# AdaLN transformer block: latent attention and top-2 routed experts

A Trainium2 kernel in raw Bass, and a series of changes to it. Each change is traced through the code, then its result is given.

The kernel runs in three stages: `prepare` loads and folds weights and projects keys and values, `attend` loops over head pairs, and `experts` projects the attention result, normalises again and applies eight experts with top-two routing. `experts` walks 16 tiles of 128 rows as NB = 4 blocks of BT = 4 tiles, and `turn(b)` runs the experts of block b while it prepares block f = b + 1. Each engine has its own instruction stream inside `nc.Block()`, and only semaphores with counted thresholds order one stream against another. Large products are split into a high and a low F32R part: in `experts` the scalar engine copies the high part, the vector engine subtracts to get the low part, and PE multiplies. The residual stays in `xs`, and SP stores a block once `down_read` has counted all its expert additions.

## The inputs

The reference program's inputs, by name, type and shape:

~~~text
L0_attn_x: float32 [1, 2048, 256]
L0_attn_w_qa: float32 [256, 96]
L0_attn_q_a_norm_w: float32 [96]
L0_attn_w_qb: float32 [96, 3072]
L0_attn_w_kva: float32 [256, 128]
L0_attn_kv_a_norm_w: float32 [64]
L0_attn_w_kvb: float32 [64, 4096]
L0_attn_w_o: float32 [2048, 256]
L0_ffn_w_gate: float32 [256, 8]
L0_ffn_wi_0: float32 [8, 256, 128]
L0_ffn_wi_1: float32 [8, 256, 128]
L0_ffn_wo: float32 [8, 128, 256]
L0_c: float32 [1, 256]
L0_wmod: float32 [256, 1536]
~~~

## The kernel

This version passes the check below. Parts that the changes do not touch are left out, as marked.

~~~python
import math
from contextlib import ExitStack
import numpy as np
import concourse.bass as bass
import concourse.mybir as mybir
F32 = mybir.dt.float32
F32R = mybir.dt.float32r
BF16 = mybir.dt.bfloat16
F16 = mybir.dt.float16
U32 = mybir.dt.uint32
ACT = mybir.ActivationFunctionType
ALU = mybir.AluOpType
AXX = mybir.AxisListType.X
P = 128
S, D = 2048, 256
H, QL, KVL = 16, 96, 64
DN, DR, DV = 128, 64, 128
E, M = 8, 128
NT = S // P
NP = H // 2
KD = D // P
BT = 4
NB = NT // BT
BW = BT * P
SCALE = 1.0 / math.sqrt(DN + DR)
LN_EPS, RMS_EPS = 1e-5, 1e-6
MASKED = -1.0e30
P_SHIFT = 10 * math.log(2.0)
NG = NT // BT
ITEMS = [(g + NG * j, h) for g in range(NG) for j in ((0, 1, 2, 3) if g % 2 else (3, 2, 1, 0)) for h in range(2)]
NI = len(ITEMS)
CHUNKS = []
FIRST = []
# ... lines 34 to 37 left out
NC = len(CHUNKS)
FIRST.append(NC)
S_RING, P_RING, PT_RING, MX_RING = 5, 8, 5, 8
assert NC % S_RING == NC % P_RING == NC % PT_RING == NI % MX_RING == 0
CREDIT = 32
ROUNDS = range(2, NI + 2)
PREP = {2 * BT * c + (3 if c % 2 else 2): c for c in range(NG)}
PART_ROUNDS = (0, 1, 2)
ADD_ROUND = 3
PREP_READS = ({"v": 1, "a": 1}, {"v": 1, "a": 1}, {"v": 1})
# ... lines 48 to 50 left out
def evac_on_vector(s):
    return CHUNKS[s % NC][1] == 3
def low_on_vector(s):
    return CHUNKS[s % NC][1] == 0
def prep_parts(r):
    return [(c, part) for start, c in PREP.items() for part, after in enumerate(PART_ROUNDS) if start + after == r]
def prep_sums(r):
    return [c for start, c in PREP.items() if start + ADD_ROUND == r]
USES = []
for _r in ROUNDS:
    USES += [("t", s) for s in chunks_of(_r - 1)] + [("q", c, part) for c, part in prep_parts(_r)]
NU = len(USES)
assert NU % 2 == 0
USE = {u: n for n, u in enumerate(USES)}
# ... lines 65 to 73 left out
READS = {e: reads(e, NU) for e in "av"}
FIRST_READS = {e: sum(r.get(e, 0) for r in PREP_READS) for e in "av"}
BASE_READS = {e: CREDIT + FIRST_READS[e] + READS[e] - reads(e, NU - FIRST[1]) for e in "av"}
BASE_USES = CREDIT + len(PREP_READS) + FIRST[1]
def lows(e, n):
    return sum(low_on_vector(s) == (e == "v") for s in range(n))
LOWS = {e: lows(e, NC) for e in "vp"}
MANY = [s for s in range(NC) if ITEMS[CHUNKS[s][0]][0] >= 4]
def adaln_block_kernel(nc, x, w_qa, q_norm, w_qb, w_kva, kv_norm, w_kvb, w_o, w_gate, wi_0, wi_1, wo, c, wmod,
                       cos_t, sin_t, cos_k, sin_k, out):
    stack = ExitStack()
    def sb(scope, name, shape, dt=F32):
        return scope.enter_context(nc.sbuf_tensor(name, shape, dt))
    def sem(name):
        return stack.enter_context(nc.semaphore(name))
    with stack:
        bank = [stack.enter_context(nc.psum_tensor(f"bank{n}", [P, BW], F32)) for n in range(8)]
# ... lines 91 to 110 left out
        wq_dram = nc.dram_tensor("wq_parts", (2, NP + 1, QL, 3 * P), F32, kind="Internal").ap()
# ... lines 112 to 115 left out
def prepare(nc, sb, sem, k):
# ... lines 117 to 120 left out
    with ExitStack() as own:
# ... lines 122 to 180 left out
        for at, hd in ((2 * P, 1), (2 * P + DR, 0)):
            moves += [(at, 0, odd[:, :, hd], -1.0), (at, 1, even[:, :, hd], 1.0)]
        def block_of(w, n, b):
            return w[:, :, bass.ds(b, 1), :].rearrange("p g a n -> p g (a n)") if n == 2 else w[:, bass.ds(b * BW, BW)]
        def product_of(n):
# ... lines 186 to 190 left out
        with nc.Block() as block:
            @block.sync
            def _(sp):
                for kd in range(KD):
                    sp.dma_start(ccol[:, kd:kd + 1], k["c"][0, kd * P:kd * P + P].rearrange("(p a) -> p a", a=1)).then_inc(ld_mod, 16)
                sp.dma_start(wm, k["wmod"].rearrange("(k p) n -> p k n", p=P)).then_inc(ld_mod, 16)
                sp.dma_start(qnw[:, :], k["q_norm"].rearrange("(p a) -> p a", a=1)).then_inc(ld_qb, 16)
                sp.dma_start(wqb, k["w_qb"].rearrange("p (h n) -> p h n", h=H)).then_inc(ld_qb, 16)
                sp.dma_start(wa[:, :, 0:QL], k["w_qa"].rearrange("(k p) n -> p k n", p=P)).then_inc(ld_a, 16)
                sp.dma_start(wa[:, :, QL:], k["w_kva"].rearrange("(k p) n -> p k n", p=P)).then_inc(ld_a, 16)
                sp.dma_start(wov, k["w_o"].rearrange("(h p) n -> p h n", p=P)).then_inc(ld_o, 16)
                sp.wait_ge(wqh_ok, 4 + len(moves))
                sp.wait_ge(wql_ok, 4 + len(moves))
                for part, w in enumerate((wq_hi, wq_lo)):
                    raw = w[:, :, :].bitcast(F32)
                    sp.dma_start(wq_dram[part, 0:NP].rearrange("g p n -> p g n"), raw).then_inc(wq_out, 16)
                    sp.dma_start(wq_dram[part, NP:NP + 1].rearrange("g p n -> p g n"), raw[:, 0:1, :]).then_inc(wq_out, 16)
                sp.wait_ge(wq_out, 64)
            @block.gpsimd
            def _(pool):
                pool.memset(ident[:, :], 0.0).then_inc(consts, 1)
                pool.memset(ident16[:, :], 0.0).then_inc(consts, 1)
                pool.memset(mask16[:, :], 0.0).then_inc(consts, 1)
                pool.memset(neg_half[:, :], -0.5).then_inc(consts, 1)
                pool.wait_ge(consts, 4)
                for m in (ident, ident16):
                    pool.affine_select(out=m[:, :], in_=m[:, :], compare_op=ALU.not_equal, fill=1.0, base=0,
                                       pattern=[[-1, P]], channel_multiplier=1).then_inc(consts, 1)
                pool.affine_select(out=mask16[:, :], in_=mask16[:, :], compare_op=ALU.is_ge, fill=MASKED, base=0,
                                   pattern=[[-1, P]], channel_multiplier=1).then_inc(consts, 1)
                with pool.Fori(0, NB) as b:
                    pool.wait_ge(var_ok, b + 1)
                    pool.tensor_tensor(out=rstd[:, :], in0=rstd[:, :], in1=neg_half[:, 0:BT], op=ALU.pow).then_inc(rstd_ok, 1)
                    pool.wait_ge(mse_ok, b + 1)
                    pool.tensor_tensor(out=rms[:, :, :].rearrange("p t n -> p (t n)"),
                                       in0=rms[:, :, :].rearrange("p t n -> p (t n)"), in1=neg_half[:, :],
                                       op=ALU.pow).then_inc(rms_ok, 1)
                    pool.wait_ge(kk_v, b * 12 + 12)
                    pool.tensor_tensor(out=kk[:, :, KVL:KVL + DR], in0=kk[:, :, KVL:KVL + DR], in1=krot[:, :, :],
                                       op=ALU.add).then_inc(kk_ok, 1)
                    vb = values[:, bass.ds(b * BT, BT), :]
                    pool.tensor_copy(vb[:, :, 0:KVL], kk[:, :, 0:KVL]).then_inc(vh_ok, 1)
                    pool.wait_ge(vh_ok, b + 1)
                    pool.tensor_tensor(out=vb[:, :, KVL:], in0=kk[:, :, 0:KVL], in1=vb[:, :, 0:KVL],
                                       op=ALU.subtract).then_inc(vl_ok, 1)
            @block.scalar
            def _(act):
                act.dma_start(xs[:, :, :], k["x"].rearrange("a (t p) d -> p (a t) d", p=P)).then_inc(ld_x, 16)
                act.dma_start(kvnw[:, :], k["kv_norm"].rearrange("(p a) -> p a", a=1)).then_inc(ld_kvb, 16)
                act.dma_start(wkvb, k["w_kvb"].rearrange("p (h n) -> p h n", h=H)).then_inc(ld_kvb, 16)
                act.dma_start(ck[:, :, :], k["cos_k"].rearrange("(t p) n -> p t n", p=P)).then_inc(ld_rope, 16)
                act.dma_start(sk[:, :, :], k["sin_k"].rearrange("(t p) n -> p t n", p=P)).then_inc(ld_rope, 16)
                for half in range(2):
                    act.dma_start(k["cos2"][half * DR:half * DR + DR, :], k["cos_t"]).then_inc(ld_rope, 16)
                    act.dma_start(k["sin2"][half * DR:half * DR + DR, :], k["sin_t"]).then_inc(ld_rope, 16)
                act.wait_ge(ld_mod, 16 * (KD + 1))
                act.activation(csilu[:, :], ccol[:, :], ACT.Silu).then_inc(silu_c, 1)
                for n, (kind, g) in enumerate(groups):
                    if n % 2 == 0:
                        act.wait_ge(wt_mm, n + 1)
                        to, of = group_out(kind, g)
                        act.activation(to, of, ACT.Copy).then_inc(wt_a, 1)
                act.wait_ge(wscaled, 2)
                for at, e, of, sgn in moves:
                    act.activation(pair_cols(wq_hi, at, e), of, ACT.Copy, scale=sgn).then_inc(wqh_ok, 1)
                for g in range(2):
                    act.wait_ge(abs_mm, g + 1)
                    for hd in range(2):
                        to, of = abs_view(wq_hi, g, hd)
                        act.activation(to, of, ACT.Copy).then_inc(wqh_ok, 1)
                act.wait_ge(mod_ok, 2)
                with act.Fori(0, NB) as b:
                    for kd in range(KD):
                        act.wait_ge(xt_mm, b * KD + kd + 1)
                        act.activation(ht[:, kd, :], bank[kd][:, :], ACT.Identity, scale=modc[:, 1, kd:kd + 1],
                                       bias=modc[:, 0, kd:kd + 1]).then_inc(ht_ok, 1)
                    for t in range(BT):
                        act.wait_ge(a_mm, b * BT + t + 1)
                        of = bank[2 + t][:, :]
                        for n, (a, w) in enumerate(((0, QL), (QL, KVL))):
                            act.activation(junk[:, t, a:a + w], of[:, a:a + w], ACT.Square, scale=1.0 / math.sqrt(w),
                                           accum_out=ms[:, t, n:n + 1]).then_inc(ms_ok, 1)
                    for n, (hi, _) in enumerate(kt):
                        act.wait_ge(kk_mm, b * 3 + n + 1)
                        act.activation(block_of(hi, n, b), product_of(n), ACT.Copy).then_inc(hi_ok, 1)
            @block.vector
            def _(dve):
                dve.wait_ge(silu_c, 1)
                for kd in range(KD):
                    dve.tensor_copy(crep[:, kd, :], csilu[:, kd:kd + 1].to_broadcast([P, P])).then_inc(crep_ok, 1)
                dve.wait_ge(ld_kvb, 32)
                dve.tensor_scalar(wkvb, wkvb, kvnw[:, :], None, ALU.mult).then_inc(wscaled, 1)
                dve.wait_ge(ld_qb, 32)
                dve.tensor_scalar(wqb, wqb, qnw[:, :], SCALE, ALU.mult, ALU.mult).then_inc(wscaled, 1)
                dve.wait_ge(mod_mm, 1)
                dve.tensor_copy(modc[:, :, :], bank[0][:, 0:4 * KD].rearrange("p (j k) -> p j k", k=KD)).then_inc(mod_ok, 1)
# ... lines 287 to 291 left out
                dve.wait_ge(gate_in, 1)
                dve.tensor_scalar(sign[:, :, :], gates[:, :, :], 0.0, 2.0, ALU.is_ge, ALU.mult).then_inc(gate_parts, 1)
                dve.scalar_tensor_tensor(out=size[:, :, :], in0=gates[:, :, :], scalar=-1.0, in1=gates[:, :, :],
                                         op0=ALU.mult, op1=ALU.max).then_inc(gate_parts, 1)
                dve.wait_ge(gate_parts, 2)
                dve.tensor_scalar(size[:, :, :], size[:, :, :], 0.25, None, ALU.max).then_inc(gate_parts, 1)
                dve.wait_ge(gate_parts, 3)
                dve.scalar_tensor_tensor(out=gates[:, :, :], in0=sign[:, :, :], scalar=-1.0, in1=size[:, :, :],
                                         op0=ALU.add, op1=ALU.mult).then_inc(gate_ok, 1)
                for n, (kind, g) in enumerate(groups):
                    if n % 2 == 1:
# ... lines 303 to 317 left out
                for n in range(NP // 2):
                    dve.wait_ge(vo_mm, n + 1)
                    dve.tensor_tensor(out=w_vo[:, 2 * n:2 * n + 2, :], in0=bank[2 + n][:, :].rearrange("p (a n) -> p a n", a=2),
                                      in1=gates[:, 0:1, :].to_broadcast([P, 2, D]), op=ALU.mult).then_inc(vo_ok, 1)
                dve.wait_ge(ld_x, 16)
                dve.wait_ge(ld_rope, 96)
                with dve.Fori(0, NB) as b:
# ... lines 325 to 334 left out
                    for t in range(BT):
                        dve.tensor_scalar(xn[:, t, :], xb[:, t, :], mv[:, t, 0:1], rstd[:, t:t + 1], ALU.subtract,
                                          ALU.mult).then_inc(xn_ok, 1)
                    dve.wait_ge(ms_ok, b * 2 * BT + 2 * BT)
                    dve.tensor_scalar(rms[:, :, :], ms[:, :, :], RMS_EPS, None, ALU.add).then_inc(mse_ok, 1)
                    dve.wait_ge(rms_ok, b + 1)
                    for t in range(BT):
# ... lines 342 to 347 left out
                        skt = sk[:, bass.ds(b * BT + t, 1), :].rearrange("p a n -> p (a n)").rearrange("p (i e) -> p i e", e=2)
                        dve.tensor_tensor(out=kk[:, t, KVL:KVL + DR], in0=rope, in1=ckt, op=ALU.mult).then_inc(kk_v, 1)
                        swapped = rope.rearrange("p (i e) -> p i e", e=2)
                        to = krot[:, t, :].rearrange("p (i e) -> p i e", e=2)
                        for e in range(2):
                            dve.tensor_tensor(out=to[:, :, e], in0=swapped[:, :, 1 - e], in1=skt[:, :, e],
                                              op=ALU.mult).then_inc(kk_v, 1)
                    for n, (hi, lo) in enumerate(kt):
                        dve.wait_ge(hi_ok, b * 3 + n + 1)
# ... lines 357 to 423 left out
def attend(nc, sb, sem, k):
# ... lines 425 to 428 left out
    BEFORE = len(PREP_READS) + FIRST[1]
    s_bank, t_bank, o_bank = bank[0:S_RING], bank[S_RING:S_RING + 2], bank[S_RING + 2]
    with ExitStack() as own:
# ... lines 432 to 456 left out
        zeroed = sem("zeroed")
        def count(n, turn, per_turn):
            return n if turn is None else turn * per_turn + n
        def wait_read(eng, hp, n):
# ... lines 461 to 471 left out
        ROT, PLAIN = (slice(DR, P), slice(0, DR)), (slice(0, DR), slice(DR, P))
        def query_cosine(dve, g, part, use):
            at = slice(g * BW, g * BW + BW)
            if part < 2:
                rot = ROT[part]
                dve.tensor_tensor(out=qf[rot, part, :], in0=bank_of(use)[rot, :], in1=cos2[rot, at],
                                  op=ALU.mult).then_inc(bank_read["v"], 1)
            else:
                dve.tensor_tensor(out=qs[:, :], in0=bank_of(use)[:, :], in1=sin2[:, at], op=ALU.mult).then_inc(bank_read["v"], 1)
        def query_plain(act, part, use):
            act.activation(qf[PLAIN[part], part, :], bank_of(use)[PLAIN[part], :], ACT.Copy).then_inc(bank_read["a"], 1)
        def query_sum(dve, hd):
            dve.tensor_tensor(out=qf[ROT[hd], hd, :], in0=qf[ROT[hd], hd, :], in1=qs[ROT[hd], :], op=ALU.add).then_inc(q_sum, 1)
        def query_high(act, g, hd, n):
            act.wait_ge(q_sum, n * 2 + (hd + 1))
            act.activation(q_hi[:, g % 2, hd, :], qf[:, hd, :], ACT.Copy).then_inc(q_hi_ok, 1)
        def query_low(pool, g, hd, n):
            pool.wait_ge(q_hi_ok, n * 2 + (hd + 1))
            pool.tensor_tensor(out=q_lo[:, g % 2, hd, :], in0=qf[:, hd, :], in1=q_hi[:, g % 2, hd, :].bitcast(F32),
                               op=ALU.subtract).then_inc(q_lo_ok, 1)
        with nc.Block() as block:
            @block.sync
            def _(sp):
                for part in range(2):
                    sp.dma_start(wq[part][:, :].bitcast(F32), wq_dram[part, 0]).then_inc(wq_in, 16)
                with sp.Fori(0, NP) as hp:
                    sp.wait_ge(use_done, hp * NU + (BASE_USES + USE["q", NG - 2, 2] + 1))
                    for part in range(2):
                        sp.dma_start(wq[part][:, :].bitcast(F32),
                                     wq_dram[part, bass.ds(hp + 1, 1)].rearrange("g p n -> (g p) n")).then_inc(wq_in, 16)
                sp.wait_ge(wq_in, 32 * (NP + 1))
            @block.gpsimd
            def _(pool):
                pool.memset(rowsum[:, :, :, :], 0.0).then_inc(zeroed, 1)
                for hd in range(2):
                    query_low(pool, 0, hd, 0)
                def low_parts(hp, s):
                    wait_read(pool, hp, use_of(s))
                    n = CHUNKS[s % NC][2] * P
                    full = pt[:, s % PT_RING, 0:n]
                    pool.tensor_tensor(out=pt_lo[:, s % PT_RING, 0:n], in0=full, in1=cut(full),
                                       op=ALU.subtract).then_inc(low_ok["p"], 1)
                for s in chunks_of(0):
                    if not low_on_vector(s):
                        low_parts(None, s)
                with pool.Fori(0, NP) as hp:
                    for r in ROUNDS:
                        for s in chunks_of(r - 1):
                            if not low_on_vector(s):
                                low_parts(hp, s)
                        for c in prep_sums(r):
                            for hd in range(2):
                                query_low(pool, (c + 1) % NG, hd, hp * NG + (c + 1))
            @block.scalar
            def _(act):
# ... lines 527 to 534 left out
                def exponentials(hp, s):
# ... lines 536 to 541 left out
                    act.activation(probs[:, s % P_RING, 0:n * P], s_bank[s % S_RING][:, 0:n * P], ACT.Exp,
                                   bias=shift[:, item % MX_RING:item % MX_RING + 1],
                                   accum_out=rowsum[:, i, h, c:c + 1] if hp is None else
                                   rowsum[:, i, bass.ds(hp * 2 + (2 * ahead + h), 1), c]).then_inc(exp_done, 1)
                def evacuate(hp, s):
                    u, n = use_of(s), CHUNKS[s % NC][2]
                    act.wait_ge(use_done, count(BASE_USES + u + 1, hp, NU))
                    act.wait_ge(pv_done, count(CREDIT + s - PT_RING + 1, hp, NC))
                    act.activation(pt[:, s % PT_RING, 0:n * P], bank_of(u)[:, 0:n * P], ACT.Copy).then_inc(bank_read["a"], 1)
                def round_of(hp, r):
                    moves = [s for s in chunks_of(r - 1) if r >= 1 and not evac_on_vector(s)]
# ... lines 553 to 576 left out
            def _(dve):
# ... lines 578 to 586 left out
                def maximum(hp, item):
                    slot, chunks = item % MX_RING, chunks_of(item)
                    for s in chunks:
# ... lines 590 to 594 left out
                        else:
                            dve.tensor_reduce(out=nmx[:, slot:slot + 1], in_=of, axis=AXX, op=ALU.max,
                                              negate=True).then_inc(row_max, 1)
                    if len(chunks) > 1:
                        ahead, s = divmod(chunks[-1], NC)
                        dve.wait_ge(chunk_max, count((ahead * len(MANY) + MANY.index(s) + 1), hp, len(MANY)))
                        dve.tensor_reduce(out=nmx[:, slot:slot + 1], in_=mx[:, slot, 0:len(chunks)], axis=AXX, op=ALU.max,
                                          negate=True).then_inc(row_max, 1)
                    dve.wait_ge(row_max, count(item + 1, hp, NI))
                    dve.tensor_scalar(shift[:, slot:slot + 1], nmx[:, slot:slot + 1], P_SHIFT, None, ALU.add).then_inc(max_ok, 1)
# ... lines 605 to 640 left out
            def _(pe):
# ... lines 642 to 671 left out
                def transpose(hp, s):
# ... lines 673 to 678 left out
                    last.then_inc(use_done, 1)
                def weigh(hp, s):
                    item, c, n = CHUNKS[s]
                    e = "v" if low_on_vector(s) else "p"
                    pe.wait_ge(low_ok[e], hp * LOWS[e] + lows(e, s + 1))
                    if s == FIRST[item]:
                        pe.wait_ge(sum_read, hp * NI + (item + 1))
                    for j in range(n):
                        key = 4 * c + j
                        high = cut(pt[:, s % PT_RING, j * P:j * P + P])
                        end = s == FIRST[item + 1] - 1 and j == n - 1
                        pe.matmul(o_bank[:, 0:2 * KVL], high, values[:, key, :], start=(c == 0 and j == 0), stop=False)
                        last = pe.matmul(o_bank[:, 0:KVL], pt_lo[:, s % PT_RING, j * P:j * P + P], values[:, key, 0:KVL],
                                         start=False, stop=end)
                    last.then_inc(pv_done, 1)
# ... lines 694 to 715 left out
def experts(nc, sb, sem, k):
# ... lines 717 to 720 left out
    with ExitStack() as own:
# ... lines 722 to 726 left out
        wi_lo = [sb(own, f"wi_{n}_lo", [P, KD, E, M], F32R) for n in range(2)]
        wo_hi = sb(own, "wo_hi", [P, E, D], F32R)
        wo_lo = sb(own, "wo_lo", [P, E, D], F32R)
        wo = w_vo
        wg = sb(own, "wg", [P, KD, E])
        rden = sb(own, "rden", [P, NT, H])
        lat_n = sb(own, "lat_n", [P, 2, H, KVL])
        lat_hi = sb(own, "lat_hi", [P, NP, P], F32R)
        lat_lo = sb(own, "lat_lo", [P, NP, P], F32R)
        stats = sb(own, "stats2", [P, BT, 6])
        mv = sb(own, "mv2", [P, BT, 2])
        rstd = sb(own, "rstd2", [P, BT])
        xn = sb(own, "xn2", [P, BT, D])
        ht = sb(own, "ht2", [P, KD, BW])
        ht_hi = sb(own, "ht2_hi", [P, KD, BW], F32R)
        ht_lo = sb(own, "ht2_lo", [P, KD, BW], F32R)
        silu = sb(own, "expert_silu", [P, 2, BW])
        stage = [xn[:, :, :].rearrange("p t (a m) -> p (t a) m", m=M), ht[:, :, :].rearrange("p k (a m) -> p (k a) m", m=M),
                 silu[:, :, :].rearrange("p k (a m) -> p (k a) m", m=M)]
        pieces = [(n, kd) for n in range(2) for kd in range(KD)]
        places = sb(own, "places", [P, E], mybir.dt.int32)
        placesf = sb(own, "placesf", [P, E])
        logits = sb(own, "logits", [P, BT, E])
        top = sb(own, "top", [P, BT, 8])
        top_at = sb(own, "top_at", [P, BT, 8], U32)
# ... lines 752 to 772 left out
        xt2_mm, ht2_ok, hth_ok, htl_ok = sem("xt2_mm"), sem("ht2_ok"), sem("hth_ok"), sem("htl_ok")
        lg_mm, lg_ok, top_ok, gap_ok, at_ok, topf_ok = (sem(n) for n in ("lg_mm", "lg_ok", "top_ok", "gap_ok", "at_ok", "topf_ok"))
        ratio_ok, tot_ok, w1_ok, w2_ok = sem("ratio_ok"), sem("tot_ok"), sem("w1_ok"), sem("w2_ok")
        routes, route_ok = sem("routes"), sem("route_ok")
        up_mm = sem("up_mm")
        silu_ok = sem("silu_ok")
        inner_ok = sem("inner_ok")
        inh_ok, inl_ok = sem("inh_ok"), sem("inl_ok")
        down_mm = sem("down_mm")
        down_read = sem("down_read")
        PASSES = ((0, 0), (0, 1), (1, 0))
        front_tile = {e: e for e in range(BT)}
        NORM_AT = BT
        with nc.Block() as block:
            @block.sync
            def _(sp):
                sp.dma_start(xs[:, :, :], k["x"].rearrange("a (t p) d -> p (a t) d", p=P)).then_inc(dma["x2_in"], 16)
                for i, (n, kd) in enumerate(pieces):
                    if i == len(stage):
                        sp.wait_ge(w_lo, 1)
                        sp.dma_start(wo[:, :, :], k["wo"].rearrange("e p d -> p e d")).then_inc(dma["wo_in"], 16)
                    if i >= len(stage):
                        sp.wait_ge(w_lo, 2 + i - len(stage))
                    sp.dma_start(stage[i % len(stage)], k[f"wi_{n}"].rearrange("e (k p) m -> k p e m", p=P)[kd]).then_inc(wi_in[i], 16)
                sp.dma_start(wg[:, :, :], k["w_gate"].rearrange("(k p) e -> p k e", p=P)).then_inc(dma["wg_in"], 16)
                rows = k["out"].rearrange("a (t p) d -> p (a t) d", p=P)
                with sp.Fori(0, NB) as b:
                    sp.wait_ge(down_read, b * (BT * E) + (BT + BT * E))
                    sp.dma_start(rows[:, bass.ds(b * BT, BT), :], xs[:, bass.ds(b * BT, BT), :]).then_inc(dma["out_ok"], 16)
                sp.wait_ge(dma["out_ok"], 16 * NB)
            @block.gpsimd
            def _(pool):
                pool.iota(places[:, :], pattern=[[1, E]], base=0, channel_multiplier=0).then_inc(place_i, 1)
                pool.wait_ge(place_i, 1)
                pool.tensor_copy(placesf[:, :], places[:, :]).then_inc(place_f, 1)
                def block_of(f):
                    for t in range(BT):
                        pool.wait_ge(flipped, f * (2 * BT) + (2 * t + 2))
                        tile = bass.ds(f * BT + t, 1)
                        pool.tensor_tensor(out=lat_n[:, t % 2], in0=lat[:, tile, :].rearrange("p a (h n) -> p (a h) n", h=H),
                                           in1=rden[:, tile, :].rearrange("p a h -> p (a h)").unsqueeze(2).to_broadcast([P, H, KVL]),
                                           op=ALU.mult).then_inc(latn_ok, 1)
                    pool.wait_ge(var2_ok, f + 1)
                    pool.tensor_tensor(out=rstd[:, :], in0=rstd[:, :], in1=neg_half[:, 0:BT], op=ALU.pow).then_inc(rstd2_ok, 1)
                pool.wait_ge(rden_ok, 1)
                block_of(0)
                pool.wait_ge(rden_ok, 2)
                with pool.Fori(0, NB - 1) as b:
                    block_of(b + 1)
            @block.scalar
            def _(act):
                def flip_high(f, t, first=False):
                    if not (first and t == 0):
                        act.wait_ge(att_mm, f * BT + t)
                    for half in range(2):
                        act.wait_ge(flipped, f * (2 * BT) + (4 + 2 * t + half + 1))
                        act.activation(lat_hi[:, 4 * half:4 * half + 4, :].rearrange("p j n -> p (j n)"),
                                       front_bank[half][:, :], ACT.Copy).then_inc(lath_ok, 1)
                def normed(f):
                    for kd in range(KD):
                        act.wait_ge(xt2_mm, f * KD + (kd + 1))
                        act.activation(ht[:, kd, :], front_bank[kd][:, :], ACT.Identity, scale=modc[:, 3, kd:kd + 1],
                                       bias=modc[:, 2, kd:kd + 1]).then_inc(ht2_ok, 1)
                def normed_high(f):
                    act.wait_ge(ht2_ok, f * KD + KD)
                    for kd in range(KD):
                        act.activation(ht_hi[:, kd, :], ht[:, kd, :], ACT.Copy).then_inc(hth_ok, 1)
                def weight_ratio(f):
                    act.wait_ge(gap_ok, f + 1)
                    act.activation(ratio[:, :], gap[:, :], ACT.Exp).then_inc(ratio_ok, 1)
                def expert_silu(b, e):
                    act.wait_ge(up_mm, b * E + (e + 1))
                    act.wait_ge(inl_ok, b * E + (e + 1))
                    act.activation(silu[:, e % 2, :], up_bank[e % 2][0][:, :], ACT.Silu).then_inc(silu_ok, 1)
                def expert_high(b, e):
                    act.wait_ge(inner_ok, b * E + (2 + e + 1))
                    act.wait_ge(down_mm, b * (BT * E) + BT * (e + 1))
                    act.activation(inner_hi[:, e % 2, :], inner[:, e % 2, :], ACT.Copy).then_inc(inh_ok, 1)
                def turn(b, last):
                    f = b + 1
                    for e in range(E):
                        if e in front_tile and not last:
                            flip_high(f, front_tile[e])
                        if e == E - 2 and not last:
                            act.wait_ge(up_mm, b * E + E)
                            normed_high(f)
                        if e < E - 1:
                            expert_silu(b, e + 1)
                            expert_high(b, e + 1)
                        elif not last:
                            expert_silu(f, 0)
                            expert_high(f, 0)
                            weight_ratio(f)
                        if e == NORM_AT and not last:
                            normed(f)
                act.activation(wvo_hi[:, :, :], w_vo[:, :, :], ACT.Copy).then_inc(w_hi, 1)
                flip_high(0, 0, True)
                for i, (n, kd) in enumerate(pieces):
                    if i > 0:
                        flip_high(0, i, True)
                    act.wait_ge(wi_in[i], 16)
                    act.activation(wi_hi[n][:, kd], stage[i % len(stage)], ACT.Copy).then_inc(w_hi, 1)
                normed(0)
                normed_high(0)
                weight_ratio(0)
                expert_silu(0, 0)
                expert_high(0, 0)
                act.wait_ge(whole_ok, 1)
                act.activation(wo_hi[:, :, :], wo[:, :, :], ACT.Copy).then_inc(w_hi, 1)
                with act.Fori(0, NB - 1) as b:
                    turn(b, False)
                turn(NB - 1, True)
            @block.vector
            def _(dve):
                def flip_low(f, t, first=False):
                    if not (first and t == 0):
                        dve.wait_ge(att_mm, f * BT + t)
                    for half in range(2):
                        dve.wait_ge(lath_ok, f * (2 * BT) + (2 * t + half + 1))
                        hi = lat_hi[:, 4 * half:4 * half + 4, :].rearrange("p j n -> p (j n)")
                        dve.tensor_tensor(out=lat_lo[:, 4 * half:4 * half + 4, :].rearrange("p j n -> p (j n)"),
                                          in0=front_bank[half][:, :], in1=hi.bitcast(F32), op=ALU.subtract).then_inc(latl_ok, 1)
                def add_attention(f, t):
                    tile = xs[:, bass.ds(f * BT + t, 1), :].rearrange("p a d -> p (a d)")
                    dve.wait_ge(att_mm, f * BT + (t + 1))
                    dve.tensor_tensor(out=tile, in0=front_bank[0][:, 0:D], in1=tile, op=ALU.add).then_inc(y_ok, 1)
                    dve.wait_ge(y_ok, f * BT + (t + 1))
                    dve.memset(turnstile[:, :], 0.0)
                    dve.bn_stats(stats[:, t, :], tile).then_inc(st2_ok, 1)
                def normalise(f):
                    dve.wait_ge(st2_ok, f * BT + BT)
                    dve.memset(turnstile[:, :], 0.0)
                    for t in range(BT):
                        dve.bn_aggr(mv[:, t, :], stats[:, t, :]).then_inc(mv2_ok, 1)
                    dve.wait_ge(mv2_ok, f * BT + BT)
                    dve.tensor_scalar(rstd[:, :], mv[:, :, 1], LN_EPS, None, ALU.add).then_inc(var2_ok, 1)
                    dve.wait_ge(rstd2_ok, f + 1)
                    for t in range(BT):
                        tile = xs[:, bass.ds(f * BT + t, 1), :].rearrange("p a d -> p (a d)")
                        dve.tensor_scalar(xn[:, t, :], tile, mv[:, t, 0:1], rstd[:, t:t + 1], ALU.subtract,
                                          ALU.mult).then_inc(xn2_ok, 1)
                def normed_low(f):
                    for kd in range(KD):
                        dve.wait_ge(hth_ok, f * KD + (kd + 1))
                        dve.tensor_tensor(out=ht_lo[:, kd, :], in0=ht[:, kd, :], in1=ht_hi[:, kd, :].bitcast(F32),
                                          op=ALU.subtract).then_inc(htl_ok, 1)
                def choose(f):
                    dve.wait_ge(lg_mm, f + 1)
                    dve.tensor_copy(logits[:, :, :], front_bank[0][:, 0:BT * E].rearrange("p (t e) -> p t e", e=E)).then_inc(lg_ok, 1)
                    dve.wait_ge(lg_ok, f + 1)
                    dve.memset(turnstile[:, :], 0.0)
                    for t in range(BT):
                        dve.max(top[:, t, :], logits[:, t, :]).then_inc(top_ok, 1)
                    dve.wait_ge(top_ok, f * BT + BT)
                    dve.tensor_tensor(out=gap[:, :], in0=top[:, :, 1], in1=top[:, :, 0], op=ALU.subtract).then_inc(gap_ok, 1)
                    for t in range(BT):
                        dve.max_index(top_at[:, t, :], top[:, t, :], logits[:, t, :]).then_inc(at_ok, 1)
                    dve.wait_ge(at_ok, f * BT + BT)
                    dve.tensor_copy(top_f[:, :, :], top_at[:, :, 0:2]).then_inc(topf_ok, 1)
                def weigh(f):
                    dve.wait_ge(ratio_ok, f + 1)
                    dve.tensor_scalar(total[:, :], ratio[:, :], 1.0, None, ALU.add).then_inc(tot_ok, 1)
                    dve.wait_ge(tot_ok, f + 1)
                    dve.reciprocal(first_w[:, :], total[:, :]).then_inc(w1_ok, 1)
                    dve.wait_ge(w1_ok, f + 1)
                    dve.tensor_tensor(out=second_w[:, :], in0=ratio[:, :], in1=first_w[:, :], op=ALU.mult).then_inc(w2_ok, 1)
                    dve.wait_ge(topf_ok, f + 1)
                    dve.wait_ge(w2_ok, f + 1)
                    for t in range(BT):
                        for n, (to, w) in enumerate(((route1, first_w), (route2, second_w))):
                            dve.tensor_scalar(to[:, t, :], placesf[:, :], top_f[:, t, n:n + 1], w[:, t:t + 1], ALU.is_equal,
                                              ALU.mult).then_inc(routes, 1)
                    dve.wait_ge(routes, f * (2 * BT) + 2 * BT)
                    dve.tensor_tensor(out=route[:, :, :], in0=route1[:, :, :], in1=route2[:, :, :], op=ALU.add).then_inc(route_ok, 1)
                def expert_inner(b, e):
                    dve.wait_ge(silu_ok, b * E + (e + 1))
                    dve.tensor_tensor(out=inner[:, e % 2, :], in0=silu[:, e % 2, :], in1=up_bank[e % 2][1][:, :],
                                      op=ALU.mult).then_inc(inner_ok, 1)
                def expert_low(b, e):
                    dve.wait_ge(inh_ok, b * E + (e + 1))
                    dve.tensor_tensor(out=inner_lo[:, e % 2, :], in0=inner[:, e % 2, :], in1=inner_hi[:, e % 2, :].bitcast(F32),
                                      op=ALU.subtract).then_inc(inl_ok, 1)
                def expert_add(b, e):
                    for t in range(BT):
                        tile = xs[:, bass.ds(b * BT + t, 1), :].rearrange("p a d -> p (a d)")
                        dve.wait_ge(down_mm, b * (BT * E) + (2 * BT + BT * e + t // 2 * 2 + 2))
                        dve.scalar_tensor_tensor(out=tile, in0=down_bank[t // 2][:, (t % 2) * D:(t % 2) * D + D],
                                                 scalar=route[:, t, e:e + 1], in1=tile, op0=ALU.mult,
                                                 op1=ALU.add).then_inc(down_read, 1)
                def turn(b, last):
                    f = b + 1
                    dve.wait_ge(route_ok, f)
                    for e in range(E):
                        if e in front_tile and not last:
                            flip_low(f, front_tile[e])
                        if e == NORM_AT and not last:
                            normalise(f)
                        if e == E - 2 and not last:
                            normed_low(f)
                        if e < E - 1:
                            expert_inner(b, e + 1)
                            expert_low(b, e + 1)
                        elif not last:
                            expert_inner(f, 0)
                            expert_low(f, 0)
                        if e in front_tile and not last:
                            add_attention(f, front_tile[e])
                        expert_add(b, e)
                        if e == E - 2 and not last:
                            choose(f)
                    if not last:
                        weigh(f)
                dve.sem_inc(inner_ok, 2)
                dve.sem_inc(inl_ok, 2)
                dve.sem_inc(down_read, BT)
                for n, tiles in enumerate((slice(0, BT), slice(BT, NT))):
                    dve.tensor_reduce(out=rden[:, tiles, :], in_=rowsum[:, tiles, 0:H, :], axis=AXX, op=ALU.add).then_inc(den_ok, 1)
                    dve.wait_ge(den_ok, n + 1)
                    dve.reciprocal(rden[:, tiles, :], rden[:, tiles, :]).then_inc(rden_ok, 1)
                dve.wait_ge(w_hi, 1)
                dve.tensor_tensor(out=wvo_lo[:, :, :], in0=w_vo[:, :, :], in1=wvo_hi[:, :, :].bitcast(F32),
                                  op=ALU.subtract).then_inc(w_lo, 1)
                flip_low(0, 0, True)
                dve.wait_ge(dma["x2_in"], 16)
                add_attention(0, 0)
                for i, (n, kd) in enumerate(pieces):
                    dve.wait_ge(w_hi, 2 + i)
                    dve.tensor_tensor(out=wi_lo[n][:, kd], in0=stage[i % len(stage)], in1=wi_hi[n][:, kd].bitcast(F32),
                                      op=ALU.subtract).then_inc(w_lo, 1)
                    if i + 1 < BT:
                        flip_low(0, i + 1, True)
                        add_attention(0, i + 1)
                normalise(0)
                normed_low(0)
                dve.wait_ge(place_f, 1)
                choose(0)
                dve.wait_ge(dma["wo_in"], 16)
                dve.tensor_tensor(out=wo[:, :, :], in0=wo[:, :, :],
                                  in1=gates[:, 1:2, :].to_broadcast([P, E, D]), op=ALU.mult).then_inc(whole_ok, 1)
                expert_inner(0, 0)
                expert_low(0, 0)
                dve.wait_ge(w_hi, 2 + len(pieces))
                dve.tensor_tensor(out=wo_lo[:, :, :], in0=wo[:, :, :], in1=wo_hi[:, :, :].bitcast(F32),
                                  op=ALU.subtract).then_inc(w_lo, 1)
                weigh(0)
                with dve.Fori(0, NB - 1) as b:
                    turn(b, False)
                turn(NB - 1, True)
            @block.tensor
            def _(pe):
                def flip(f, t):
                    pe.wait_ge(latn_ok, f * BT + (t + 1))
                    if t > 0:
                        pe.wait_ge(y_ok, f * BT + t)
                    flat = lat_n[:, t % 2].rearrange("p h n -> p (h n)")
                    for half in range(2):
                        for j in range(4):
                            at = (4 * half + j) * P
                            last = pe.transpose(front_bank[half][:, j * P:j * P + P], flat[:, at:at + P], ident[:, :])
                        last.then_inc(flipped, 1)
                def project(f, t):
                    pe.wait_ge(lath_ok, f * (2 * BT) + (2 * t + 2))
# ... lines 1035 to 1065 left out
                def down(b, e):
                    pe.wait_ge(inh_ok, b * E + (e + 1))
                    pe.wait_ge(inl_ok, b * E + (2 + e + 1))
                    for t in range(BT):
# ... lines 1070 to 1075 left out
                        last.then_inc(down_mm, 1)
                def turn(b, last):
                    f = b + 1
                    for e in range(E):
                        if e in front_tile and not last:
                            if front_tile[e] == 0:
                                pe.wait_ge(lg_ok, f)
                            flip(f, front_tile[e])
                        if e < E - 1:
                            up(b, e + 1)
                        elif not last:
                            up(f, 0)
                        if e in front_tile and not last:
                            project(f, front_tile[e])
                        if e == NORM_AT + 1 and not last:
                            flip_normed(f)
                        down(b, e)
                        if e == E - 2 and not last:
                            gate(f)
# ... lines 1095 to 1110 left out
NAMES = ["L0_attn_x", "L0_attn_w_qa", "L0_attn_q_a_norm_w", "L0_attn_w_qb", "L0_attn_w_kva", "L0_attn_kv_a_norm_w",
# ... lines 1112 to 1117 left out
def kernel(**inputs):
# ... lines 1119 to 1127 left out
    args = [nc.dram_tensor(n, a.shape, mybir.dt.from_np(a.dtype), kind="ExternalInput").ap() for n, a in arrays.items()]
    out = nc.dram_tensor("out_0", (1, S, D), F32, kind="ExternalOutput").ap()
# ... lines 1130 to 1133 left out
~~~

## The check

Each version is built for the chip and then run in the instruction-level simulator with its race detector on. The run must end, and the outputs must be finite and agree with the reference within bounds. A version can fail by a data race (a PSUM bank conflict among them), a semaphore race, a deadlock, NaN or inf, wrong values, a read of memory that it has not written, or a refusal by the build. The simulator fills memory that was never written with NaN and refuses most reads of bytes that still belong to an earlier tile.

## Change 1, to the kernel above

~~~diff
--- before.py
+++ after.py
@@ -736,6 +736,7 @@
         stats = sb(own, "stats2", [P, BT, 6])
         mv = sb(own, "mv2", [P, BT, 2])
         rstd = sb(own, "rstd2", [P, BT])
+        euler = sb(own, "euler", [P, BT])
         xn = sb(own, "xn2", [P, BT, D])
         ht = sb(own, "ht2", [P, KD, BW])
         ht_hi = sb(own, "ht2_hi", [P, KD, BW], F32R)
@@ -805,20 +806,31 @@
                 pool.iota(places[:, :], pattern=[[1, E]], base=0, channel_multiplier=0).then_inc(place_i, 1)
                 pool.wait_ge(place_i, 1)
                 pool.tensor_copy(placesf[:, :], places[:, :]).then_inc(place_f, 1)
-                def block_of(f):
-                    for t in range(BT):
-                        pool.wait_ge(flipped, f * (2 * BT) + (2 * t + 2))
-                        tile = bass.ds(f * BT + t, 1)
-                        pool.tensor_tensor(out=lat_n[:, t % 2], in0=lat[:, tile, :].rearrange("p a (h n) -> p (a h) n", h=H),
-                                           in1=rden[:, tile, :].rearrange("p a h -> p (a h)").unsqueeze(2).to_broadcast([P, H, KVL]),
-                                           op=ALU.mult).then_inc(latn_ok, 1)
+                pool.memset(euler[:, :], math.e).then_inc(place_f, 1)
+                def normalise_sums(f, t):
+                    pool.wait_ge(flipped, f * (2 * BT) + (2 * t + 2))
+                    tile = bass.ds(f * BT + t, 1)
+                    pool.tensor_tensor(out=lat_n[:, t % 2], in0=lat[:, tile, :].rearrange("p a (h n) -> p (a h) n", h=H),
+                                       in1=rden[:, tile, :].rearrange("p a h -> p (a h)").unsqueeze(2).to_broadcast([P, H, KVL]),
+                                       op=ALU.mult).then_inc(latn_ok, 1)
+                def turn(f, last):
+                    for t in (2, 3):
+                        normalise_sums(f, t)
                     pool.wait_ge(var2_ok, f + 1)
                     pool.tensor_tensor(out=rstd[:, :], in0=rstd[:, :], in1=neg_half[:, 0:BT], op=ALU.pow).then_inc(rstd2_ok, 1)
+                    if not last:
+                        for t in (0, 1):
+                            normalise_sums(f + 1, t)
+                    pool.wait_ge(gap_ok, f + 1)
+                    pool.tensor_tensor(out=ratio[:, :], in0=euler[:, :], in1=gap[:, :], op=ALU.pow).then_inc(ratio_ok, 1)
+                pool.wait_ge(place_f, 2)
                 pool.wait_ge(rden_ok, 1)
-                block_of(0)
+                for t in (0, 1):
+                    normalise_sums(0, t)
                 pool.wait_ge(rden_ok, 2)
-                with pool.Fori(0, NB - 1) as b:
-                    block_of(b + 1)
+                with pool.Fori(0, NB - 1) as f:
+                    turn(f, False)
+                turn(NB - 1, True)
             @block.scalar
             def _(act):
                 def flip_high(f, t, first=False):
@@ -837,9 +849,6 @@
                     act.wait_ge(ht2_ok, f * KD + KD)
                     for kd in range(KD):
                         act.activation(ht_hi[:, kd, :], ht[:, kd, :], ACT.Copy).then_inc(hth_ok, 1)
-                def weight_ratio(f):
-                    act.wait_ge(gap_ok, f + 1)
-                    act.activation(ratio[:, :], gap[:, :], ACT.Exp).then_inc(ratio_ok, 1)
                 def expert_silu(b, e):
                     act.wait_ge(up_mm, b * E + (e + 1))
                     act.wait_ge(inl_ok, b * E + (e + 1))
@@ -862,7 +871,6 @@
                         elif not last:
                             expert_silu(f, 0)
                             expert_high(f, 0)
-                            weight_ratio(f)
                         if e == NORM_AT and not last:
                             normed(f)
                 act.activation(wvo_hi[:, :, :], w_vo[:, :, :], ACT.Copy).then_inc(w_hi, 1)
@@ -874,7 +882,6 @@
                     act.activation(wi_hi[n][:, kd], stage[i % len(stage)], ACT.Copy).then_inc(w_hi, 1)
                 normed(0)
                 normed_high(0)
-                weight_ratio(0)
                 expert_silu(0, 0)
                 expert_high(0, 0)
                 act.wait_ge(whole_ok, 1)
@@ -944,6 +951,7 @@
                                               ALU.mult).then_inc(routes, 1)
                     dve.wait_ge(routes, f * (2 * BT) + 2 * BT)
                     dve.tensor_tensor(out=route[:, :, :], in0=route1[:, :, :], in1=route2[:, :, :], op=ALU.add).then_inc(route_ok, 1)
+                    dve.wait_ge(route_ok, f + 1)
                 def expert_inner(b, e):
                     dve.wait_ge(silu_ok, b * E + (e + 1))
                     dve.tensor_tensor(out=inner[:, e % 2, :], in0=silu[:, e % 2, :], in1=up_bank[e % 2][1][:, :],
@@ -961,7 +969,6 @@
                                                  op1=ALU.add).then_inc(down_read, 1)
                 def turn(b, last):
                     f = b + 1
-                    dve.wait_ge(route_ok, f)
                     for e in range(E):
                         if e in front_tile and not last:
                             flip_low(f, front_tile[e])
@@ -977,11 +984,11 @@
                             expert_low(f, 0)
                         if e in front_tile and not last:
                             add_attention(f, front_tile[e])
+                        if e == 0:
+                            weigh(b)
                         expert_add(b, e)
                         if e == E - 2 and not last:
                             choose(f)
-                    if not last:
-                        weigh(f)
                 dve.sem_inc(inner_ok, 2)
                 dve.sem_inc(inl_ok, 2)
                 dve.sem_inc(down_read, BT)
@@ -1004,7 +1011,7 @@
                         add_attention(0, i + 1)
                 normalise(0)
                 normed_low(0)
-                dve.wait_ge(place_f, 1)
+                dve.wait_ge(place_f, 2)
                 choose(0)
                 dve.wait_ge(dma["wo_in"], 16)
                 dve.tensor_tensor(out=wo[:, :, :], in0=wo[:, :, :],
@@ -1014,7 +1021,6 @@
                 dve.wait_ge(w_hi, 2 + len(pieces))
                 dve.tensor_tensor(out=wo_lo[:, :, :], in0=wo[:, :, :], in1=wo_hi[:, :, :].bitcast(F32),
                                   op=ALU.subtract).then_inc(w_lo, 1)
-                weigh(0)
                 with dve.Fori(0, NB - 1) as b:
                     turn(b, False)
                 turn(NB - 1, True)
~~~

The change computes `ratio` on GpSimd as a power of `euler` instead of an `Exp` on the scalar engine, regroups the `lat_n` products, and moves `weigh(b)` into expert 0 of `turn`. Two things are to be checked: whether GpSimd's new order of waits on `flipped`, `var2_ok` and `gap_ok` can always advance, and whether `gap`, `ratio`, `top_f` and `route` each hold the right block when read.

`flip_high` waits for `flipped` at 8f + 4 + 2t + half + 1, so tile t of block f brings it to 8f + 2t + 6. `normalise_sums` for tiles 0 and 1 of block f + 1 asks for 8f + 10 and 8f + 12, the transposes of tiles 2 and 3 of block f. GpSimd gets there past `var2_ok` at f + 1, which `normalise(f)` raises after `st2_ok` has counted all four tiles, so both are met. `gap_ok` at f + 1 comes from `choose(f)`, issued before the vector engine's `turn(f)`. The products GpSimd still owes, tiles 2 and 3 of block f + 1, are flipped only inside `turn(f)`. Every wait can advance.

`weigh(b)` runs at expert 0 and `choose(b + 1)` at expert 6. In between, `ratio_ok` at b + 1 shows that `gap` was read, `w2_ok` that `ratio` was read, and `routes` that `top_f` was read. GpSimd rewrites `ratio` only past `gap_ok` at b + 2. `dve.wait_ge(route_ok, f + 1)` completes `route` before `expert_add(b, 0)`, and each block is weighed once.

Verdict: it passes the check.

Result: the version passed the check.

## Change 2, to the kernel above

~~~diff
--- before.py
+++ after.py
@@ -782,7 +782,7 @@
         down_read = sem("down_read")
         PASSES = ((0, 0), (0, 1), (1, 0))
         front_tile = {e: e for e in range(BT)}
-        NORM_AT = BT
+        NORM_AT, LOGITS_AT = BT + 1, BT + 2
         with nc.Block() as block:
             @block.sync
             def _(sp):
~~~

The change raises `NORM_AT` from `BT` to `BT + 1`, so `normalise`, `normed` and `flip_normed` run one expert later, and defines `LOGITS_AT`. Two things are to be checked: whether `flip_normed`, `normed`, `normed_high`, `normed_low` and `gate` still wait on one another without a cycle, and whether `xn`, `ht` and `front_bank` are written only after their last readers and read only once complete.

At e = 5 the vector engine issues `normalise(f)`, and the scalar engine ends with `normed(f)`. At e = 6 PE issues `up(b, 7)`, `flip_normed(f)`, `down(b, 6)`, `gate(f)`; the scalar engine starts with `up_mm` at 8b + 8 and `normed_high(f)`; the vector engine issues `normed_low(f)` and later `choose(f)`. `up(b, 7)`, which completes that `up_mm` count, precedes `flip_normed(f)`. The expert steps now ahead of the front, such as `expert_high(b, 6)` and `expert_add(b, 4)`, wait on `inner_ok` and `down_mm`, which are expert semaphores. No circle forms.

`normalise(f)` rewrites `xn` after the vector engine has passed `normed_low(b)`, whose `hth_ok` follows `normed(b)` and its wait on `xt2_mm`. The old `xn` has therefore been transposed. The readers `normed_low(b)` and `choose(b)` of the old front also precede it. `add_attention(f, 3)` reads `front_bank[0]` at e = 3, and `st2_ok` at 4f + 4 closes that before `normalise(f)`. `normed(f)` reads behind `xt2_mm`, `normed_high(f)` behind `ht2_ok`, `normed_low(f)` behind `hth_ok`, so each of these reads finds its buffer complete. `gate(f)` writes the `front_bank[0]` that `normed(f)` reads, and now only `down(b, 6)` stands between it and `flip_normed(f)`; the `inh_ok` that `down(b, 6)` needs is raised ahead of `normed(f)`, so it does not order the two. `gate(0)` has to run before any `inh_ok`, because `choose(0)` waits for `lg_mm` ahead of `expert_inner(0, 0)`, so `gate` already needs its own wait on the front, in lines left out, and the change does not touch it.

Verdict: it passes the check.

Result: the version passed the check.

## Change 3, on top of change 1

~~~diff
--- before.py
+++ after.py
@@ -1011,7 +1011,7 @@
                         add_attention(0, i + 1)
                 normalise(0)
                 normed_low(0)
-                dve.wait_ge(place_f, 2)
+                dve.wait_ge(place_f, 1)
                 choose(0)
                 dve.wait_ge(dma["wo_in"], 16)
                 dve.tensor_tensor(out=wo[:, :, :], in0=wo[:, :, :],
@@ -1021,6 +1021,7 @@
                 dve.wait_ge(w_hi, 2 + len(pieces))
                 dve.tensor_tensor(out=wo_lo[:, :, :], in0=wo[:, :, :], in1=wo_hi[:, :, :].bitcast(F32),
                                   op=ALU.subtract).then_inc(w_lo, 1)
+                weigh(0)
                 with dve.Fori(0, NB - 1) as b:
                     turn(b, False)
                 turn(NB - 1, True)
~~~

The change lowers the vector engine's `place_f` wait before `choose(0)` from 2 to 1 and adds a `weigh(0)` call before the loop whose `turn` calls `weigh(b)`. Two things are to be checked: whether `place_f` at 1 guarantees that `placesf` is written, and whether the thresholds on `tot_ok`, `w1_ok`, `w2_ok` and `routes` in every `weigh` call cover that call's own writes.

GpSimd raises `place_f` by the `tensor_copy` into `placesf` and again by the `memset` of `euler`. `choose` does not touch `placesf`; `weigh` reads it, past `dve.wait_ge(ratio_ok, f + 1)`. GpSimd raises `ratio_ok` only after its own `pool.wait_ge(place_f, 2)`. So `placesf` is written before its first read, and the lowered wait does no harm.

Each `weigh` call adds 1 to `tot_ok`, `w1_ok` and `w2_ok` and 8 to `routes`. The added `weigh(0)` leaves them at 1, 1, 1 and 8. On the loop's first trip `turn(0)` calls `weigh(0)` again. `ratio_ok` at 1 is already met, the `tensor_scalar` writes `total` anew, and `dve.wait_ge(tot_ok, f + 1)` asks for 1, which the first call supplied.

`dve.reciprocal(first_w[:, :], total[:, :])` then reads `total` with nothing placing it after the new write. The Vector engine page of the Trainium skill says that the drain between two vector instructions does not make such a read safe. The other three counts are one call ahead as well, but `total` is read first, and that is a data race.

Verdict: it fails with a data race.

Result: the version failed with a data race.

~~~text
RaceCondition: Single-core race (core 0)
READ(total) without proper synchronization with prior op WRITE(total) which is DVE instruction #2119, but this READ is only synchronized with DVE instructions through #2116.
Prior Instruction I-6119 : DVE TensorScalarPtr wait:S[ratio_ok]>=R[DVE_tmp_6082] out=[dt.float32@total_set:[[4, 128], [1, 4]]] in=[dt.float32@ratio_set:[[4, 128], [1, 4]], 1] op0=AluOpType.add reverse0=False op1=AluOpType.bypass reverse1=False apply_transpose=False is_tensor_scalar_addr=False is_scalar_tensor_tensor=False is_tensor_tensor_scan=False negate_second_output=False  update:S[tot_ok]++1
Current Instruction I-6121 : DVE Reciprocal wait:S[tot_ok]>=R[DVE_tmp_6082] out=[dt.float32@first_w_set:[[4, 128], [1, 4]]] in=[dt.float32@total_set:[[4, 128], [1, 4]]]  update:S[w1_ok]++1
  F
~~~
